# Modulated recurrent mixing block, then two-group top-two mixture of experts

A Trainium2 kernel in raw Bass, and a series of changes to it. Each change is traced through the code, then its result is given.

The first stage walks the tokens in steps of 512, four steps to a batch row, and normalises, projects, scans, adds the residual and routes every token of each step to two experts in each of two groups. The Vector, Scalar, Pool and Tensor engines run separate instruction streams. Counting semaphores order them, and `cnt` gives the count expected through each step. Pool scatters every token's row number and weight into an expert-sorted list in DRAM. The last stage walks that list tile by tile with four weight slots in `wt` and eight gathered input slots in `xg`, and adds the weighted expert outputs into `out`.

## The inputs

The reference program's inputs, by name, type and shape:

~~~text
L0_attn_x: float32 [8, 2048, 512]
L0_attn_time_decay: float32 [512]
L0_attn_time_first: float32 [512]
L0_attn_Wk: float32 [512, 512]
L0_attn_Wv: float32 [512, 512]
L0_attn_Wr: float32 [512, 512]
L0_attn_Wo: float32 [512, 512]
L0_attn_ln_gamma: float32 [512]
L0_attn_ln_beta: float32 [512]
L0_ffn_router_w0: float32 [512, 32]
L0_ffn_wg0: float32 [32, 512, 256]
L0_ffn_wu0: float32 [32, 512, 256]
L0_ffn_wd0: float32 [32, 256, 512]
L0_ffn_router_w1: float32 [512, 32]
L0_ffn_wg1: float32 [32, 512, 256]
L0_ffn_wu1: float32 [32, 512, 256]
L0_ffn_wd1: float32 [32, 256, 512]
L0_c: float32 [8, 512]
L0_wmod: float32 [512, 3072]
~~~

## The kernel

This version passes the check below. Parts that the changes do not touch are left out, as marked.

~~~python
from contextlib import ExitStack
import concourse.bass as bass
import concourse.mybir as mybir
P = 128
F32 = mybir.dt.float32
F32R = mybir.dt.float32r
BF16 = mybir.dt.bfloat16
U32 = mybir.dt.uint32
ALU = mybir.AluOpType
ACT = mybir.ActivationFunctionType
AX_X = mybir.AxisListType.X
EPS = 1e-5
TT = 512
TJ = TT // P
BANK = 512
NBANK = 8
CA1, SA, CB1, SB, GA, GBH = range(6)
PROJ = ((0, 1, 2), (8, 9, 10), (11, 12, 13), (18, 20, 21))
OUTP, RANK, BACKT, LOGIT, FRONTT = 3, 7, 14, 19, 22
GROUPS = 26
def wait(eng, sem, value):
    if isinstance(value, int) and value <= 0:
        return
    eng.wait_ge(sem, value)
def gate(eng, *waits):
    waits = [(sem, value if isinstance(value, int) else eng.to_reg(value)) for sem, value in waits]
    if not isinstance(waits[0][1], int):
        eng.wait_ge(waits[0][0], 1)
    for sem, value in waits:
        wait(eng, sem, value)
def cnt(b, s, per, k):
    if isinstance(b, int):
        return (4 * b + s) * per + k
    return b * (4 * per) + (s * per + k)
def dcnt(b, s, k=1):
    q = 16 * k
    if isinstance(b, int):
        return (2 * b + s // 2 + 1) * q
    return b * (2 * q) + (s // 2 + 1) * q
def jobs_of(s):
    first = (0, 4, 7, 10, 14)
    return range(first[s], first[s + 1])
JOBS = 14
SPLITS = 12
def jn(b, j, per, k):
    if isinstance(b, int):
        return (b * JOBS + j) * per + k
    return b * (JOBS * per) + (j * per + k)
def jout(b, j):
    done = max(j - 2, 0)
    if isinstance(b, int):
        return (b * SPLITS + done) * 32
    return b * (SPLITS * 32) + done * 32
PARTS = ((0, 2048), (1024, 3072), (4096, 5120))
def build(nc, x, vec, wkvr, wo, rw, wex, cT, wmod, out):
    B, T, C = x.shape
    N = B * T
    KC = C // P
    STEPS = N // TT
    SPB = T // TT
    G, E = 2, rw.shape[1] // 2
    GE = G * E
    H = 256
    WROW = KC * 2 * H + (H // P) * C
    ROWS = GE * N // P
    TILES = 2 * N // P + E
    SLOTS = G * TILES
    COLS = -(-SLOTS // P)
# ... lines 69 to 71 left out
    mod_d = nc.dram_tensor("mod_d", (B, 6 * C), F32, kind="Internal").ap()
    h2g_d = nc.dram_tensor("h2g_d", (N + P, 2 * C), F32, kind="Internal").ap()
    list_d = nc.dram_tensor("list_d", ((ROWS + 1) * P, 2), F32, kind="Internal").ap()
    wsp_d = nc.dram_tensor("wsp_d", (GE * P, 2 * WROW), F32, kind="Internal").ap()
    with ExitStack() as whole:
        ident = whole.enter_context(nc.sbuf_tensor("ident", [P, P], F32))
        ps = whole.enter_context(nc.psum_tensor("ps", [P, NBANK, BANK], F32))
        base = whole.enter_context(nc.sbuf_tensor("base", [P, GE], F32))
        first_entry = whole.enter_context(nc.sbuf_tensor("first_entry", [P, GE], F32))
# ... lines 81 to 83 left out
def stage_a(nc, L):
    B, KC, GE, E, G, C = L["B"], L["KC"], L["GE"], L["E"], L["G"], L["C"]
# ... lines 86 to 88 left out
    ROWS = L["ROWS"]
    R = TJ * G
    with ExitStack() as ctx:
        def sb(name, shape, dt=F32):
            return ctx.enter_context(nc.sbuf_tensor(name, shape, dt))
        def sem(name):
            return nc.alloc_semaphore(name)
# ... lines 96 to 178 left out
        x_split = sem("x_split")
        kv_ready, carry, wk_ready, scan = sem("kv_ready"), sem("carry"), sem("wk_ready"), sem("scan")
        wkv_ready = sem("wkv_ready")
        x1_ready = sem("x1_ready")
        b_stats, b_aggr, b_var = sem("b_stats"), sem("b_aggr"), sem("b_var")
# ... lines 184 to 186 left out
        rank_read, base_moved, at_hit, at_sum = sem("rank_read"), sem("base_moved"), sem("at_hit"), sem("at_sum")
        slot_ready, id_ready, w_ready = sem("slot_ready"), sem("id_ready"), sem("w_ready")
        wo_scaled, stg_lo = sem("wo_scaled"), sem("stg_lo")
        def bank(s, q):
            return ps[:, (s * GROUPS + q) % NBANK, :]
        def worked(n, q):
            if n < 0:
                return n == -1 and q >= FRONTT
            behind = 2 if q == RANK else 1 if OUTP <= q < RANK or BACKT <= q < BACKT + KC or q == LOGIT else 0
            return n - behind >= 0 and n - behind < 4 * B
# ... lines 197 to 217 left out
        def _(sp):
            def load_x(b, s):
                row = (b * (4 * TT) + s * TT) if s < 4 else ((b + 1) % B) * (4 * TT) + (s - 4) * TT
                gate(sp, (x1_out, cnt(b, s - 4, 16, 16)), (h2_half, cnt(b, s - 4, 4, 4)))
                sp.dma_start(xin[:, s % 4], xf[bass.ds(row, TT), :].rearrange("(j p) c -> p j c", p=P)
                             ).then_inc(x_in[s % 4], 16)
            def store_x1(b, s):
                wait(sp, x1_ready, cnt(b, s, 4, 4))
                row = b * (4 * TT) + s * TT
                sp.dma_start(out[bass.ds(row, TT), :].rearrange("(j p) c -> p j c", p=P), xin[:, s % 4]
                             ).then_inc(x1_out, 16)
            def store_h2(b, s):
                wait(sp, h2_ready, cnt(b, s, 4, 4))
                row = b * (4 * TT) + s * TT
                sp.dma_start(h2g_d[bass.ds(row, TT), 0:C].rearrange("(j p) c -> p j c", p=P), h2[:]
                             ).then_inc(h2_out, 16)
            def spread_gate(b):
                sp.dma_start(h2g_d[bass.ds(b * (4 * TT), 4 * TT), C:2 * C],
                             mod_d[bass.ds(b, 1), GBH * C:(GBH + 1) * C].to_broadcast([4 * TT, C])
                             ).then_inc(gb_out, 16)
            def load_mod(b, first, n, sem_):
                sp.dma_start(mod[:, first:first + n, :].rearrange("p r c -> p (r c)"),
                             mod_d[bass.ds(b, 1), first * C:(first + n) * C].to_broadcast([P, n * C])
                             ).then_inc(sem_, 16)
            def split_at(b, j):
                e, part = (j - 2) // 3, (j - 2) % 3
                return bass.ds(b * (4 * P) + e * P, P), part
            def stage_out(b, j):
                wait(sp, stg_lo, jn(b, j, 1, 1))
                if j >= 2:
                    rows, part = split_at(b, j)
                    for col, tile in zip(PARTS[part], (shigh[:].bitcast(F32), sraw[:])):
                        sp.dma_start(wsp_d[rows, col:col + 1024], tile).then_inc(stg_out, 16)
# ... lines 251 to 312 left out
            def split3(o, lh, ll, rh, rl, first, last):
                nc.tensor.matmul(o, lh, rh, start=first, stop=False)
                nc.tensor.matmul(o, lh, rl, start=False, stop=False)
                return nc.tensor.matmul(o, ll, rh, start=False, stop=last)
# ... lines 317 to 327 left out
            def back(b, s):
                pe.wait_ge(h2_ready, cnt(b, s - 1, 4, 4))
                for k in range(KC):
                    bank_free(pe, b, s, BACKT + k)
                    for j in range(TJ):
                        last = nc.tensor.transpose(bank(s, BACKT + k)[:, j * P:(j + 1) * P],
                                                   h2[:, j, k * P:(k + 1) * P], ident[:])
                    last.then_inc(backT_done, 1)
# ... lines 336 to 344 left out
            def front(b, s):
                pe.wait_ge(z_ready, cnt(b, s + 1, 4, 4))
                for k in range(KC):
                    bank_free(pe, b, s, FRONTT + k)
                    for j in range(TJ):
                        last = nc.tensor.transpose(bank(s, FRONTT + k)[:, j * P:(j + 1) * P],
                                                   hb[:, j, k * P:(k + 1) * P], ident[:])
                    last.then_inc(frontT_done, 1)
# ... lines 353 to 402 left out
        def _(act):
            def chunk_k(b, s, dc):
                act.wait_ge(proj_done, cnt(b, s, 12, 3 * dc + 1))
                wait(act, kv_ready, cnt(b, s, 4, dc))
                nc.scalar.activation(kb[:], bank(s, PROJ[dc][0]), ACT.Identity,
                                     bias=bias[:, 0, dc:dc + 1]).then_inc(k_biased, 1)
            def chunk_r(b, s, dc):
                act.wait_ge(proj_done, cnt(b, s, 12, 3 * dc + 3))
                wait(act, s_split, cnt(b, s, 4, dc - 1))
                nc.scalar.activation(sg[:, dc % 2, :], bank(s, PROJ[dc][2]), ACT.Sigmoid,
                                     bias=bias[:, 2, dc:dc + 1]).then_inc(r_sig, 1)
            def hi(b, s, dc):
                act.wait_ge(s_ready, cnt(b, s, 4, dc + 1))
                wait(act, out_done, cnt(b, s - 1, 4, 4))
                nc.scalar.copy(sTh[:, dc, :], sg[:, dc % 2, :]).then_inc(s_hi, 1)
# ... lines 418 to 426 left out
            def soften(b, s):
                act.wait_ge(top_kept, cnt(b, s, 2, 2))
                wait(act, w_ready, cnt(b, s - 1, 2, 2))
                nc.scalar.activation(e2[:], d2[:], ACT.Exp).then_inc(exped, 1)
                for r in range(R):
                    nc.scalar.activation(ex[:, r, :], lgt[:, r, :], ACT.Exp, bias=nm[:, r:r + 1],
                                         accum_out=den[:, r:r + 1]).then_inc(exped, 1)
            def turned(b, s):
                for k in range(KC):
                    act.wait_ge(backT_done, cnt(b, s - 1, 4, k + 1))
                    wait(act, logit_done, cnt(b, s - 2, 1, 1))
                    if k == 0 and isinstance(b, int) and b == 0 and s == 1:
                        act.wait_ge(listed, 32)
                    nc.scalar.copy(h2T[:, k, :], bank(s, BACKT + k)).then_inc(h2T_copied, 1)
            def logits(b, s):
                act.wait_ge(logit_done, cnt(b, s - 1, 1, 1))
                wait(act, top_idx, cnt(b, s - 2, 8, 8))
                nc.scalar.copy(lgt[:].rearrange("p r e -> p (r e)"), bank(s, LOGIT)[:, 0:R * E]).then_inc(lg_copied, 1)
            def normed(b, s):
                act.wait_ge(g_nm, cnt(b, s + 1, 1, 1))
                for j in range(TJ):
                    nc.scalar.activation(hb[:, j, :], hb[:, j, :], ACT.Identity,
                                         bias=nmg[:, j:j + 1], scale=rsg[:, j:j + 1]).then_inc(z_ready, 1)
            def front(b, s):
                for k in range(KC):
                    act.wait_ge(frontT_done, cnt(b, s + 1, 4, k + 1))
                    wait(act, proj_done, cnt(b, s, 12, 12))
                    nc.scalar.copy(xTh[:, k, :], bank(s, FRONTT + k)).then_inc(x_hi, 1)
# ... lines 455 to 472 left out
                chunk_k(b, s, 3)
                if back_too:
                    logits(b, s)
                hi(b, s, 2)
                stage_hi(b, jobs[2])
                front(b, s)
                chunk_r(b, s, 3)
                hi(b, s, 3)
                for j in jobs[3:]:
                    stage_hi(b, j)
            normed(0, -1)
            front(0, -1)
            for s in range(4):
                step(0, s, True)
            with act.Fori(1, B) as b:
                for s in range(4):
                    step(b, s, False)
            soften(B, -2)
            turned(B, 0)
            logits(B, 0)
            soften(B, -1)
        @block.gpsimd
        def _(pool):
            def rstd(var_sem, var, per_done, rs, done, b, s):
                pool.wait_ge(var_sem, cnt(b, s, 1, 1))
                wait(pool, per_done, cnt(b, s - 1, 4, 4))
                nc.gpsimd.tensor_tensor(rs[:], var[:], half[:], ALU.pow).then_inc(done, 1)
            def receive(b, s, dc):
                pool.wait_ge(wkv_ready, cnt(b, s, 4, dc + 1))
                pool.wait_ge(r_sig, cnt(b, s, 4, dc + 1))
                nc.gpsimd.tensor_tensor(sg[:, dc % 2, :], sg[:, dc % 2, :], aa[:, dc % 2, :], ALU.mult
                                        ).then_inc(s_ready, 1)
            def scale_wo(b, j):
                if j == 0:
                    pool.wait_ge(ga_in, (b + 1) * 16 if isinstance(b, int) else b * 16 + 16)
                pool.wait_ge(stg_in, jn(b, j, 16, 16))
                half = sraw[:].rearrange("p (k d) -> p k d", k=2)
                nc.gpsimd.tensor_tensor(half, half, mod[:, GA:GA + 1, :].to_broadcast([P, 2, C]),
                                        ALU.mult).then_inc(wo_scaled, 1)
            def stage_lo(b, j):
                pool.wait_ge(stg_hi, jn(b, j, 1, 1))
                if j < 2:
                    dst, high = (t[:, 2 * j:2 * j + 2, :].rearrange("p k d -> p (k d)") for t in (wol, woh))
                else:
                    dst, high = sraw[:].bitcast(F32R), shigh[:]
                nc.gpsimd.tensor_tensor(dst, sraw[:], high.bitcast(F32), ALU.subtract).then_inc(stg_lo, 1)
            def lo(b, s, dc):
                pool.wait_ge(s_hi, cnt(b, s, 4, dc + 1))
                wait(pool, out_done, cnt(b, s - 1, 4, 4))
                nc.gpsimd.tensor_tensor(sTl[:, dc, :], sg[:, dc % 2, :], sTh[:, dc, :].bitcast(F32),
                                        ALU.subtract).then_inc(s_split, 1)
            def scatter(b, s, first, last):
                if first == 0:
                    if isinstance(b, int) and b == 0 and s == 0:
                        pool.wait_ge(listed, 32)
                    gate(pool, (slot_ready, cnt(b, s, 1, 1)), (w_ready, cnt(b, s, 2, 2)), (id_ready, cnt(b, s, 1, 1)))
                for i in range(first, last):
                    nc.gpsimd.indirect_dma_start(
                        out=list_d, out_offset=bass.IndirectOffsetOnAxis(ap=sidx[:, s % 2, i:i + 1], axis=0),
                        in_=pairs[:, s % 2, i, :], in_offset=None).then_inc(scattered[s % 2], 16)
            def step(b, s, first):
                old = not (first and s < 2)
                jobs = list(jobs_of(s))
                rstd(f_var, vaf, h_ready, rsf, f_rstd, b, s + 1)
                if s == 0:
                    scale_wo(b, 0)
                receive(b, s, 0)
                lo(b, s, 0)
                rstd(g_var, vag, z_ready, rsg, g_rstd, b, s + 1)
                if not (first and s == 0):
                    rstd(b_var, vab, h2_ready, rsb, b_rstd, b, s - 1)
                if old:
                    scatter(b, s - 2, 0, 5)
                stage_lo(b, jobs[0])
                receive(b, s, 1)
                if old:
                    scatter(b, s - 2, 5, 7)
                lo(b, s, 1)
                if s == 0:
                    scale_wo(b, 1)
                if old:
                    scatter(b, s - 2, 7, 10)
                stage_lo(b, jobs[1])
                receive(b, s, 2)
                if old:
                    scatter(b, s - 2, 10, 12)
                lo(b, s, 2)
                stage_lo(b, jobs[2])
                if old:
                    scatter(b, s - 2, 12, 16)
                receive(b, s, 3)
                lo(b, s, 3)
                for j in jobs[3:]:
                    stage_lo(b, j)
            rstd(f_var, vaf, h_ready, rsf, f_rstd, 0, 0)
            rstd(g_var, vag, z_ready, rsg, g_rstd, 0, 0)
            for s in range(4):
                step(0, s, True)
            with pool.Fori(1, B) as b:
                for s in range(4):
                    step(b, s, False)
            rstd(b_var, vab, h2_ready, rsb, b_rstd, B, -1)
            scatter(B, -2, 0, 16)
            scatter(B, -1, 0, 16)
            pool.wait_ge(scattered[0], 2 * B * 16 * 16)
            pool.wait_ge(scattered[1], 2 * B * 16 * 16)
        @block.vector
        def _(dve):
            V = nc.vector
            def norm_front(b, s, part):
                u = s % 4
                if part == 0:
                    dve.wait_ge(x_in[u], 16 * (b + s // 4 + 1) if isinstance(b, int) else b * 16 + (s // 4 + 1) * 16)
                    for j in range(TJ):
                        wait(dve, f_aggr, cnt(b, s - 1, 4, 4))
                        V.bn_stats(stf[:, j, :], xin[:, u, j, :]).then_inc(f_stats, 1)
                    for j in range(TJ):
                        gate(dve, (f_stats, cnt(b, s, 4, j + 1)),
                             (f_var, cnt(b, s - 1, 1, 1)), (h_half, cnt(b, s - 1, 4, 4)))
                        V.bn_aggr(mvf[:, j, :], stf[:, j, :]).then_inc(f_aggr, 1)
                    dve.wait_ge(f_aggr, cnt(b, s, 4, 4))
                    wait(dve, f_rstd, cnt(b, s - 1, 1, 1))
                    V.tensor_scalar(vaf[:], mvf[:, :, 1], EPS, None, ALU.add).then_inc(f_var, 1)
                elif part == 1:
                    if s % 4 == 0:
                        row = b + s // 4
                        dve.wait_ge(modf_in, 16 * (row + 1) if isinstance(b, int) else b * 16 + (s // 4 + 1) * 16)
                    wait(dve, frontT_done, cnt(b, s - 1, 4, 4))
                    for j in range(TJ):
                        V.scalar_tensor_tensor(out=hb[:, j, :], in0=xin[:, u, j, :], scalar=mvf[:, j, 0:1],
                                               in1=mod[:, CA1, :], op0=ALU.subtract, op1=ALU.mult).then_inc(h_half, 1)
                elif part == 2:
                    dve.wait_ge(f_rstd, cnt(b, s, 1, 1))
                    for j in range(TJ):
                        dve.wait_ge(h_half, cnt(b, s, 4, j + 1))
                        V.scalar_tensor_tensor(out=hb[:, j, :], in0=hb[:, j, :], scalar=rsf[:, j:j + 1],
                                               in1=mod[:, SA, :], op0=ALU.mult, op1=ALU.add).then_inc(h_ready, 1)
                    for j in range(TJ):
                        dve.wait_ge(h_ready, cnt(b, s, 4, j + 1))
                        wait(dve, g_aggr, cnt(b, s - 1, 4, 4))
                        V.bn_stats(stg[:, j, :], hb[:, j, :]).then_inc(g_stats, 1)
                    for j in range(TJ):
                        gate(dve, (g_stats, cnt(b, s, 4, j + 1)),
                             (g_var, cnt(b, s - 1, 1, 1)), (g_nm, cnt(b, s - 1, 1, 1)))
                        V.bn_aggr(mvg[:, j, :], stg[:, j, :]).then_inc(g_aggr, 1)
                    dve.wait_ge(g_aggr, cnt(b, s, 4, 4))
                    wait(dve, g_rstd, cnt(b, s - 1, 1, 1))
                    V.tensor_scalar(vag[:], mvg[:, :, 1], EPS, None, ALU.add).then_inc(g_var, 1)
                else:
                    dve.wait_ge(g_rstd, cnt(b, s, 1, 1))
                    wait(dve, z_ready, cnt(b, s - 1, 4, 4))
                    V.scalar_tensor_tensor(out=nmg[:], in0=mvg[:, :, 0], scalar=-1.0, in1=rsg[:],
                                           op0=ALU.mult, op1=ALU.mult).then_inc(g_nm, 1)
            def split_x(b, s):
                for k in range(KC):
                    dve.wait_ge(x_hi, cnt(b, s + 1, 4, k + 1))
                    V.tensor_tensor(xTl[:, k, :], bank(s, FRONTT + k), xTh[:, k, :].bitcast(F32),
                                    ALU.subtract).then_inc(x_split, 1)
            def chunk(b, s, dc):
                u = dc % 2
                dve.wait_ge(k_biased, cnt(b, s, 4, dc + 1))
                dve.wait_ge(proj_done, cnt(b, s, 12, 3 * dc + 2))
                wait(dve, wkv_ready, cnt(b, s, 4, dc))
                V.scalar_tensor_tensor(out=kv[:], in0=bank(s, PROJ[dc][1]), scalar=bias[:, 1, dc:dc + 1],
                                       in1=kb[:], op0=ALU.add, op1=ALU.mult).then_inc(kv_ready, 1)
                wait(dve, wkv_ready, cnt(b, s, 4, dc))
                wait(dve, totaled, cnt(b, s, 4, dc))
                if s == 0:
                    V.memset(cs[:, 0:1], 0.0).then_inc(carry, 1)
                else:
                    V.tensor_copy(cs[:, 0:1], total[:, dc:dc + 1]).then_inc(carry, 1)
                dve.wait_ge(kv_ready, cnt(b, s, 4, dc + 1))
                wait(dve, scan, cnt(b, s, 4, dc))
                V.scalar_tensor_tensor(out=wk[:], in0=kv[:], scalar=gs[:, dc, s:s + 1],
                                       in1=pw[:, dc, :], op0=ALU.mult, op1=ALU.mult).then_inc(wk_ready, 1)
                dve.wait_ge(wk_ready, cnt(b, s, 4, dc + 1))
                dve.wait_ge(carry, cnt(b, s, 4, dc + 1))
                V.tensor_tensor_scan(cs[:, 1:TT + 1], ones[:, 0:1].to_broadcast([P, TT]), wk[:],
                                     cs[:, 0:1], ALU.mult, ALU.add).then_inc(scan, 1)
                dve.wait_ge(scan, cnt(b, s, 4, dc + 1))
                V.tensor_copy(total[:, dc:dc + 1], cs[:, TT:TT + 1]).then_inc(totaled, 1)
                wait(dve, s_ready, cnt(b, s, 4, dc - 1))
                V.scalar_tensor_tensor(out=aa[:, u, :], in0=kv[:], scalar=tfc[:, dc:dc + 1],
                                       in1=cs[:, 0:TT], op0=ALU.mult, op1=ALU.add).then_inc(wkv_ready, 1)
            def residual(b, s):
                u = s % 4
                for j in range(TJ):
                    dve.wait_ge(out_done, cnt(b, s, 4, j + 1))
                    V.tensor_tensor(xin[:, u, j, :], bank(s + 1, OUTP + j), xin[:, u, j, :],
                                    ALU.add).then_inc(x1_ready, 1)
                    dve.wait_ge(x1_ready, cnt(b, s, 4, j + 1))
                    wait(dve, b_aggr, cnt(b, s - 1, 4, 4))
                    V.bn_stats(stb[:, j, :], xin[:, u, j, :]).then_inc(b_stats, 1)
                for j in range(TJ):
                    gate(dve, (b_stats, cnt(b, s, 4, j + 1)),
                         (b_var, cnt(b, s - 1, 1, 1)), (h2_half, cnt(b, s - 1, 4, 4)))
                    V.bn_aggr(mvb[:, j, :], stb[:, j, :]).then_inc(b_aggr, 1)
                dve.wait_ge(b_aggr, cnt(b, s, 4, 4))
                wait(dve, b_rstd, cnt(b, s - 1, 1, 1))
                V.tensor_scalar(vab[:], mvb[:, :, 1], EPS, None, ALU.add).then_inc(b_var, 1)
            def modulate(b, s):
                if s == 0:
                    dve.wait_ge(modb_in, (b + 1) * 16 if isinstance(b, int) else b * 16 + 16)
                wait(dve, h2_out, cnt(b, s - 1, 16, 16))
                wait(dve, backT_done, cnt(b, s - 1, 4, 4))
                for j in range(TJ):
                    V.scalar_tensor_tensor(out=h2[:, j, :], in0=xin[:, s % 4, j, :], scalar=mvb[:, j, 0:1],
                                           in1=mod[:, CB1, :], op0=ALU.subtract, op1=ALU.mult).then_inc(h2_half, 1)
                dve.wait_ge(b_rstd, cnt(b, s, 1, 1))
                for j in range(TJ):
                    dve.wait_ge(h2_half, cnt(b, s, 4, j + 1))
                    V.scalar_tensor_tensor(out=h2[:, j, :], in0=h2[:, j, :], scalar=rsb[:, j:j + 1],
                                           in1=mod[:, SB, :], op0=ALU.mult, op1=ALU.add).then_inc(h2_ready, 1)
            def topk(b, s):
                for r in range(R):
                    if r == 0:
                        gate(dve, (lg_copied, cnt(b, s, 1, 1)),
                             (top_idx, cnt(b, s - 1, 8, 8)), (top_kept, cnt(b, s - 1, 2, 2)))
                    V.max(m8[:, r, :], lgt[:, r, :]).then_inc(top_max, 1)
                for r in range(R):
                    gate(dve, (top_max, cnt(b, s, 8, r + 1)), (idx_f, cnt(b, s - 1, 1, 1)))
                    V.max_index(i8[:, r, :], m8[:, r, :], lgt[:, r, :]).then_inc(top_idx, 1)
                wait(dve, exped, cnt(b, s - 1, 9, 9))
# ... lines 696 to 711 left out
            def place(b, s):
# ... lines 713 to 727 left out
                wv = pairs[:, u, :, 1].rearrange("p (r k) -> p r k", k=2)
                V.reciprocal(wv[:, :, 0], den[:]).then_inc(w_ready, 1)
                dve.wait_ge(at_hit, cnt(b, s, 1, 1))
                wait(dve, slot_ready, cnt(b, s - 1, 1, 1))
                V.tensor_reduce(slf[:], hit[:], AX_X, ALU.add).then_inc(at_sum, 1)
                dve.wait_ge(w_ready, cnt(b, s, 2, 1))
                V.tensor_tensor(wv[:, :, 1], e2[:], wv[:, :, 0], ALU.mult).then_inc(w_ready, 1)
                V.tensor_scalar(pairs[:, u, :, 0], pairs[:, u, :, 0], 2.0 * TT, None, ALU.add).then_inc(id_ready, 1)
                dve.wait_ge(at_sum, cnt(b, s, 1, 1))
                V.tensor_copy(sidx[:, u, :].rearrange("p (r k) -> p k r", k=2), slf[:]).then_inc(slot_ready, 1)
            def step(b, s, first):
                norm_front(b, s + 1, 1)
# ... lines 740 to 770 left out
def setup(nc, L, A):
    B, KC, C, E, GE = L["B"], L["KC"], L["C"], L["E"], L["GE"]
# ... lines 773 to 784 left out
    ORDER = (SA, CA1, GA, SB, CB1, GBH)
    with ExitStack() as ctx:
        def sem(name):
            return nc.alloc_semaphore(name)
# ... lines 789 to 815 left out
        @block.gpsimd
        def _(pool):
            g = nc.gpsimd
            g.memset(ident[:], 0.0).then_inc(filled, 1)
# ... lines 820 to 834 left out
            g.iota(iota[:], [[1, E]], base=0, channel_multiplier=0, allow_small_or_imprecise_dtypes=True)
            pool.wait_ge(filled, 2)
            g.affine_select(out=ident[:], in_=ident[:], compare_op=ALU.not_equal, fill=1.0, base=0,
                            pattern=[[-1, P]], channel_multiplier=1)
# ... lines 839 to 841 left out
        def _(act):
            act.wait_ge(small_in, 80)
            nc.scalar.activation(tdc[:], tdc[:], ACT.Sigmoid).then_inc(sig, 1)
            nc.scalar.activation(tfc[:], tfc[:], ACT.Sigmoid).then_inc(sig, 1)
            nc.scalar.activation(csig, cin, ACT.Sigmoid).then_inc(sig, 1)
            for w in range(3):
                act.wait_ge(scaled, KC * (w + 1))
                nc.scalar.copy(wTh[:, w], raw[w]).then_inc(hi, 1)
# ... lines 850 to 869 left out
        def _(dve):
            V = nc.vector
            n = [0]
            def link(ins):
                n[0] += 1
                ins.then_inc(chain, 1)
                dve.wait_ge(chain, n[0])
# ... lines 877 to 917 left out
def stage_c(nc, L):
    KC, C, H, N, E, GE, G, B = L["KC"], L["C"], L["H"], L["N"], L["E"], L["GE"], L["G"], L["B"]
    ROWS, TILES, SLOTS, COLS = L["ROWS"], L["TILES"], L["SLOTS"], L["COLS"]
    ps, ident, base, first_entry = L["ps"], L["ident"], L["base"], L["first_entry"]
    h2g_d, list_d, wsp_d, wex, out = L["h2g_d"], L["list_d"], L["wsp_d"], L["wex"][1], L["out"]
    HC = H // P
    GU = 2 * KC * 2 * H
    W = 4
    RING = 8
    NIT = SLOTS // 8
    PER = TILES // W
    with ExitStack() as ctx:
        def sb(name, shape, dt=F32):
            return ctx.enter_context(nc.sbuf_tensor(f"c_{name}", shape, dt))
        def sem(name):
            return ctx.enter_context(nc.semaphore(f"c_{name}"))
# ... lines 934 to 944 left out
        place = sb("place", [P, COLS])
        past = sb("past", [P, COLS, GE])
        ended = sb("ended", [P, COLS, GE])
        eidx = sb("eidx", [P, COLS])
        began = sb("began", [P, COLS])
        lim = sb("lim", [P, COLS])
        over = sb("over", [P, COLS])
        row = sb("row", [P, COLS])
        rowu = sb("rowu", [P, COLS], U32)
        lists = sb("lists", [P, COLS, P, 2])
        idx = sb("idx", [P, COLS * P], U32)
        ws = sb("ws", [P, COLS * P])
        eord = sb("eord", [1, COLS * P], U32)
        wt = sb("wt", [P, W, 2 * KC * 2 * H + 2 * HC * C], F32R)
        xg = sb("xg", [P, RING, 2 * C])
        xh = sb("xh", [P, 2, KC, P], F32R)
        xl = sb("xl", [P, 2, KC, P], F32R)
        sil = sb("sil", [P, 2, H])
        hh = sb("hh", [P, 2, H])
        hTh = sb("hTh", [P, 2, HC, P], F32R)
        hTl = sb("hTl", [P, 2, HC, P], F32R)
        yo = sb("yo", [P, 4, C])
        wc = sb("wc", [P, 4])
        stg = sb("stg", [P, 1024])
        sgh = sb("sgh", [P, 1024], F32R)
        numbered, chain, listed, l_in = sem("numbered"), sem("chain"), sem("listed"), sem("l_in")
        t_done, t_idx, t_ws, t_exp = sem("t_done"), sem("t_idx"), sem("t_ws"), sem("t_exp")
        w_gu, w_d = ([sem(f"{n}{u}") for u in range(W)] for n in ("w_gu", "w_d"))
        x_in = [sem(f"x_in{r}") for r in range(RING)]
        xT_done, gu_done, hT_done, y_done = sem("xT_done"), sem("gu_done"), sem("hT_done"), sem("y_done")
        x_hi, x_lo, silu, h_ready, h_hi, h_lo = (sem(n) for n in ("x_hi", "x_lo", "silu", "h_ready", "h_hi", "h_lo"))
        wc_ready, y_ready, added = sem("wc_ready"), sem("y_ready"), sem("added")
        stg_in, stg_hi, stg_lo, stg_out = sem("stg_in"), sem("stg_hi"), sem("stg_lo"), sem("stg_out")
        def cp(it, s, k=1):
            return it * 8 + (s + k)
        def rnd(it, s, w):
            return it * (8 // w * 16) + (s // w + 1) * 16
        def job(it, k, per=1):
            return it * (3 * per) + (k + 1) * per
        block = ctx.enter_context(nc.Block())
        @block.sync
        def _(sp):
            def expert(n):
                return sp.value_load(eord[0:1, bass.ds(n, 1)], min_val=0, max_val=GE - 1)
            def weights(it, s):
                u = s % W
                n = it * 8 + s
                e = expert(n)
                loads = ((w_gu[u], gu_done, 0, GU), (w_d[u], y_done, GU, GU + 2 * HC * C))
                if isinstance(n, int) and n < W:
                    for sem_, _, a, z in loads:
                        sp.dma_start(wt[:, u, a:z].bitcast(F32), wsp_d[bass.ds(e * P, P), a:z]).then_inc(sem_, 16)
                    return
                for sem_, used, a, z in loads:
                    gate(sp, (used, cp(it, s - W)))
                    old = expert(n - W)
                    with sp.If_ne(sp.to_reg(e), sp.to_reg(old)):
                        sp.dma_start(wt[:, u, a:z].bitcast(F32), wsp_d[bass.ds(e * P, P), a:z]).then_inc(sem_, 16)
                    with sp.Else():
                        sp.sem_inc(sem_, 16)
            def split_in(it, k):
                rows = bass.ds(it * P, P)
                wait(sp, stg_out, job(it, k - 1, 32))
                sp.dma_start(stg[:], wex[rows, k * 1024:(k + 1) * 1024]).then_inc(stg_in, 16)
            def split_out(it, k):
                rows = bass.ds(it * P + E * P, P)
                sp.wait_ge(stg_lo, job(it, k))
                for col, tile in zip(PARTS[k], (sgh[:].bitcast(F32), stg[:])):
                    sp.dma_start(wsp_d[rows, col:col + 1024], tile).then_inc(stg_out, 16)
            def turn(it, splitting):
                for s in range(8):
                    if splitting and s in (0, 3, 6):
                        split_in(it, s // 3)
                    weights(it, s)
                    if splitting and s in (2, 5, 7):
                        split_out(it, s // 3)
            sp.wait_ge(t_exp, 1)
            turn(0, True)
            with sp.Fori(1, E) as it:
                turn(it, True)
            sp.wait_ge(stg_out, E * 3 * 32)
            with sp.Fori(E, NIT) as it:
                turn(it, False)
            for u in range(W):
                sp.wait_ge(w_gu[u], 16 * (SLOTS // W))
                sp.wait_ge(w_d[u], 16 * (SLOTS // W))
        @block.gpsimd
        def _(pool):
            def gather(n):
                nc.gpsimd.indirect_dma_start(
                    out=xg[:, n % RING, :], out_offset=None, in_=h2g_d,
                    in_offset=bass.IndirectOffsetOnAxis(ap=idx[:, n:n + 1], axis=0)).then_inc(x_in[n % RING], 16)
            nc.gpsimd.iota(slot[:], [[P, COLS]], base=0, channel_multiplier=1).then_inc(numbered, 1)
            list_rows = list_d.rearrange("(r n) c -> r (n c)", n=P)
            pool.wait_ge(listed, 1)
            for c in range(COLS):
                nc.gpsimd.indirect_dma_start(
                    out=lists[:, c].rearrange("p n c -> p (n c)"), out_offset=None, in_=list_rows,
                    in_offset=bass.IndirectOffsetOnAxis(ap=rowu[:, c:c + 1], axis=0)).then_inc(l_in, 16)
            pool.wait_ge(t_idx, 1)
            for n in range(RING):
                gather(n)
            for n in range(SLOTS):
                pool.wait_ge(y_ready, n + 1)
                if n > 0:
                    pool.wait_ge(added, 16 * n)
                nc.gpsimd.indirect_dma_start(
                    out=out, out_offset=bass.IndirectOffsetOnAxis(ap=idx[:, n:n + 1], axis=0),
                    in_=yo[:, n % 4, :], in_offset=None, compute_op=ALU.add).then_inc(added, 16)
                if n + RING < SLOTS:
                    gather(n + RING)
            pool.wait_ge(added, 16 * SLOTS)
        @block.tensor
        def _(pe):
            def split3(o, lh, ll, rh, rl, first, last):
                nc.tensor.matmul(o, lh, rh, start=first, stop=False)
                nc.tensor.matmul(o, lh, rl, start=False, stop=False)
                return nc.tensor.matmul(o, ll, rh, start=False, stop=last)
            def turn_x(it, s):
                r = s % RING
                pe.wait_ge(x_in[r], rnd(it, s, RING))
                wait(pe, x_lo, cp(it, s - 2))
                for k in range(KC):
                    last = nc.tensor.transpose(ps[:, 4 + s % 2, k * P:(k + 1) * P],
                                               xg[:, r, k * P:(k + 1) * P], ident[:])
                last.then_inc(xT_done, 1)
            def gate_up(it, s):
                u, v = s % W, s % 2
                pe.wait_ge(x_lo, cp(it, s))
                pe.wait_ge(w_gu[u], rnd(it, s, W))
                wait(pe, h_ready, cp(it, s - 2))
                for k in range(KC):
                    hi, lo = (wt[:, u, a + k * 2 * H:a + (k + 1) * 2 * H] for a in (0, GU // 2))
                    last = split3(ps[:, v, :], xh[:, v, k, :], xl[:, v, k, :], hi, lo, k == 0, k == KC - 1)
                last.then_inc(gu_done, 1)
            def turn_h(it, s):
                v = s % 2
                pe.wait_ge(h_ready, cp(it, s))
                wait(pe, h_lo, cp(it, s - 2))
                for q in range(HC):
                    last = nc.tensor.transpose(ps[:, 2 + v, q * P:(q + 1) * P], hh[:, v, q * P:(q + 1) * P], ident[:])
                last.then_inc(hT_done, 1)
            def down(it, s):
                u, v = s % W, s % 2
                pe.wait_ge(h_lo, cp(it, s))
                pe.wait_ge(w_d[u], rnd(it, s, W))
                wait(pe, y_ready, cp(it, s - 2))
                for q in range(HC):
                    hi, lo = (wt[:, u, a + q * C:a + (q + 1) * C] for a in (GU, GU + HC * C))
# ... lines 1094 to 1120 left out
        def _(act):
            def swish(it, s):
                act.wait_ge(gu_done, cp(it, s))
                wait(act, h_ready, cp(it, s - 2))
                nc.scalar.activation(sil[:, s % 2, :], ps[:, s % 2, 0:H], ACT.Silu).then_inc(silu, 1)
            def xhi(it, s):
                act.wait_ge(xT_done, cp(it, s))
                wait(act, gu_done, cp(it, s - 2))
                nc.scalar.copy(xh[:, s % 2].rearrange("p k t -> p (k t)"), ps[:, 4 + s % 2, :]).then_inc(x_hi, 1)
            def hhi(it, s):
                act.wait_ge(hT_done, cp(it, s))
                wait(act, y_done, cp(it, s - 2))
                nc.scalar.copy(hTh[:, s % 2].rearrange("p q t -> p (q t)"), ps[:, 2 + s % 2, 0:H]).then_inc(h_hi, 1)
            def weight(it, s):
                wait(act, y_ready, cp(it, s - 4))
                nc.scalar.copy(wc[:, s % 4:s % 4 + 1], ws[:, bass.ds(it * 8 + s, 1)]).then_inc(wc_ready, 1)
            def stage_hi(it, k):
                act.wait_ge(stg_in, job(it, k, 16))
                nc.scalar.copy(sgh[:], stg[:]).then_inc(stg_hi, 1)
# ... lines 1140 to 1158 left out
        def _(dve):
            V = nc.vector
            n = [0]
            def link(ins):
                n[0] += 1
                ins.then_inc(chain, 1)
                dve.wait_ge(chain, n[0])
# ... lines 1166 to 1205 left out
                def flat(k):
                    return ps[:, 2 * k:2 * k + 2, :].rearrange("p a b -> p (a b)")[:, 0:COLS * P]
# ... lines 1208 to 1213 left out
            def hidden(it, s):
                v = s % 2
                dve.wait_ge(silu, cp(it, s))
                wait(dve, hT_done, cp(it, s - 2))
                V.tensor_tensor(hh[:, v, :], ps[:, v, H:2 * H], sil[:, v, :], ALU.mult).then_inc(h_ready, 1)
            def xlo(it, s):
                dve.wait_ge(x_hi, cp(it, s))
                V.tensor_tensor(xl[:, s % 2].rearrange("p k t -> p (k t)"), ps[:, 4 + s % 2, :],
                                xh[:, s % 2].rearrange("p k t -> p (k t)").bitcast(F32), ALU.subtract).then_inc(x_lo, 1)
            def hlo(it, s):
                dve.wait_ge(h_hi, cp(it, s))
                V.tensor_tensor(hTl[:, s % 2].rearrange("p q t -> p (q t)"), ps[:, 2 + s % 2, 0:H],
                                hTh[:, s % 2].rearrange("p q t -> p (q t)").bitcast(F32), ALU.subtract).then_inc(h_lo, 1)
            def weigh(it, s):
                dve.wait_ge(y_done, cp(it, s))
                dve.wait_ge(wc_ready, cp(it, s))
                wait(dve, added, (it * 8 + (s - 3)) * 16)
                V.scalar_tensor_tensor(out=yo[:, s % 4, :], in0=ps[:, 6 + s % 2, :], scalar=wc[:, s % 4:s % 4 + 1],
                                       in1=xg[:, s % RING, C:2 * C], op0=ALU.mult, op1=ALU.mult).then_inc(y_ready, 1)
            def stage_lo(it, k):
                dve.wait_ge(stg_hi, job(it, k))
                V.tensor_tensor(stg[:].bitcast(F32R), stg[:], sgh[:].bitcast(F32), ALU.subtract).then_inc(stg_lo, 1)
# ... lines 1236 to 1256 left out
def kernel(**inputs):
# ... lines 1258 to 1262 left out
    E, C, H = a["L0_ffn_wg0"].shape
    KC, HC = C // P, H // P
    def experts(i):
        wg, wu = (a[f"L0_ffn_{n}{i}"].reshape(E, KC, P, H) for n in ("wg", "wu"))
        gu = np.stack([wg, wu], axis=3).transpose(0, 2, 1, 3, 4).reshape(E * P, KC * 2 * H)
        wd = a[f"L0_ffn_wd{i}"].reshape(E, HC, P, C).transpose(0, 2, 1, 3).reshape(E * P, HC * C)
        return np.concatenate([gu, wd], axis=1)
# ... lines 1270 to 1283 left out
    t = {n: nc.dram_tensor(n, v.shape, mybir.dt.from_np(v.dtype), kind="ExternalInput").ap()
         for n, v in arrays.items()}
    out = nc.dram_tensor("out", (x.shape[0] * x.shape[1] + P, C), mybir.dt.from_np(x.dtype), kind="ExternalOutput").ap()
# ... lines 1287 to 1291 left out
~~~

## The check

Each version is built for the chip and then run in the instruction-level simulator with its race detector on. The run must end, and the outputs must be finite and agree with the reference within bounds. A version can fail by a data race (a PSUM bank conflict among them), a semaphore race, a deadlock, NaN or inf, wrong values, a read of memory that it has not written, or a refusal by the build. The simulator fills memory that was never written with NaN and refuses most reads of bytes that still belong to an earlier tile.

## Change 1, to the kernel above

~~~diff
--- before.py
+++ after.py
@@ -523,9 +523,11 @@
                                         ALU.subtract).then_inc(s_split, 1)
             def scatter(b, s, first, last):
                 if first == 0:
+                    pool.wait_ge(slot_ready, cnt(b, s, 1, 1))
+                    pool.wait_ge(w_ready, cnt(b, s, 2, 2))
+                    pool.wait_ge(id_ready, cnt(b, s, 1, 1))
                     if isinstance(b, int) and b == 0 and s == 0:
                         pool.wait_ge(listed, 32)
-                    gate(pool, (slot_ready, cnt(b, s, 1, 1)), (w_ready, cnt(b, s, 2, 2)), (id_ready, cnt(b, s, 1, 1)))
                 for i in range(first, last):
                     nc.gpsimd.indirect_dma_start(
                         out=list_d, out_offset=bass.IndirectOffsetOnAxis(ap=sidx[:, s % 2, i:i + 1], axis=0),
@@ -995,9 +997,9 @@
                     for sem_, _, a, z in loads:
                         sp.dma_start(wt[:, u, a:z].bitcast(F32), wsp_d[bass.ds(e * P, P), a:z]).then_inc(sem_, 16)
                     return
+                old = expert(n - W)
                 for sem_, used, a, z in loads:
-                    gate(sp, (used, cp(it, s - W)))
-                    old = expert(n - W)
+                    sp.wait_ge(used, cp(it, s - W))
                     with sp.If_ne(sp.to_reg(e), sp.to_reg(old)):
                         sp.dma_start(wt[:, u, a:z].bitcast(F32), wsp_d[bass.ds(e * P, P), a:z]).then_inc(sem_, 16)
                     with sp.Else():
~~~

In `scatter` the change replaces `gate` with three plain waits ahead of the `listed` wait, and in `weights` it replaces `gate` with `sp.wait_ge` and computes `old` once before the loop. Two things are to be checked: whether `scatter` issues no DMA before the `sidx` and `pairs` it reads are complete, and whether `old` and `e` hold the right experts at both `If_ne` tests.

`scatter` reads `sidx[:, s % 2, i:i + 1]` and `pairs[:, s % 2, i, :]`. In `place`, the copy into `sidx` adds 1 to `slot_ready`, two instructions on the weight column of `pairs` add 1 each to `w_ready`, and one on the id column adds 1 to `id_ready`. Step (0, 0) is awaited at 1, 2 and 1. In the `Fori`, `s - 2 = -2` gives 4b - 1, 8b - 2 and 4b - 1, the totals through that step. The Trainium skill's page "DMA: Bandwidth & Descriptors" puts a DMA's wait on the issuing sequencer before dispatch, so no DMA leaves early. The `listed` wait after them only adds a condition.

`expert` reads `eord`, guarded by `sp.wait_ge(t_exp, 1)` before the first `turn`. The waits in the loop are on `gu_done` and `y_done`, which do not guard `eord`, so `old` is the same ahead of them. Slot `u = s % W` repeats every 4 tiles, so tile n - 4 held it, and neither branch alters `e` or `old`. Both tests compare the right experts.

Verdict: it passes the check.

Result: the version passed the check.

## Change 2, on top of change 1

~~~diff
--- before.py
+++ after.py
@@ -634,7 +634,7 @@
                 u = dc % 2
                 dve.wait_ge(k_biased, cnt(b, s, 4, dc + 1))
                 dve.wait_ge(proj_done, cnt(b, s, 12, 3 * dc + 2))
-                wait(dve, wkv_ready, cnt(b, s, 4, dc))
+                wait(dve, wk_ready, cnt(b, s, 4, dc))
                 V.scalar_tensor_tensor(out=kv[:], in0=bank(s, PROJ[dc][1]), scalar=bias[:, 1, dc:dc + 1],
                                        in1=kb[:], op0=ALU.add, op1=ALU.mult).then_inc(kv_ready, 1)
                 wait(dve, wkv_ready, cnt(b, s, 4, dc))
~~~

The change makes the write of `kv` in `chunk` wait on `wk_ready` instead of `wkv_ready`, at the same count. Two things are to be checked: whether the previous chunk's read of `kv` for `aa` is ordered before `kv` is overwritten, and whether the remaining `wkv_ready` wait still orders that chunk's read of `cs` before the write of `cs[:, 0:1]`.

`chunk` issues six Vector instructions, into `kv`, `cs[:, 0:1]`, `wk`, `cs[:, 1:TT + 1]`, `total` and `aa`. The third and the sixth read `kv`; they increment `wk_ready` and `wkv_ready`. At dc = 2 of step (0, 0) the write of `kv` waits for `wk_ready` at 2, which chunk 1's third instruction meets. `k_biased` comes from `chunk_k`, whose `kv_ready` wait at 2 reaches only chunk 1's first instruction, and `proj_done` counts finished projections. Inside chunk 1 the furthest wait is on `scan`, the fourth; its `s_ready` wait has count 0 and is skipped. None of these covers the sixth. The Trainium skill's page "VectorE: DVE Perf Modes" calls the gap between Vector instructions start-to-start, not a data-visibility fence. So the write of `kv` races with the read `in0=kv[:]` for `aa`.

The remaining `wait(dve, wkv_ready, cnt(b, s, 4, dc))` stands before the `memset` of `cs[:, 0:1]`. At 2 it covers chunk 1's sixth instruction, which reads `cs[:, 0:TT]`, so `cs` is ordered. It stands behind the write of `kv` and cannot order that one.

Verdict: it fails with a data race.

Result: the version failed with a data race.

~~~text
RaceCondition: Single-core race (core 0)
WRITE(kv) without proper synchronization with prior op READ(kv) which is DVE instruction #125, but this WRITE is only synchronized with DVE instructions through #123.
Prior Instruction I-5146 : DVE TensorScalarPtr out=[dt.float32@aa_set+512:[[1024, 128], [1, 512]]] in=[dt.float32@kv_set:[[512, 128], [1, 512]], dt.float32@tfc_set+1:[[4, 128], [1, 1]], dt.float32@cs_set:[[513, 128], [1, 512]]] op0=AluOpType.mult reverse0=False op1=AluOpType.add reverse1=False apply_transpose=False is_tensor_scalar_addr=False is_scalar_tensor_tensor=True is_tensor_tensor_scan=False negate_second_output=False  update:S[wkv_ready]++1
[cut]
~~~

## Change 3, to the kernel above

~~~diff
--- before.py
+++ after.py
@@ -632,7 +632,7 @@
                 u = dc % 2
                 dve.wait_ge(k_biased, cnt(b, s, 4, dc + 1))
                 dve.wait_ge(proj_done, cnt(b, s, 12, 3 * dc + 2))
-                wait(dve, wkv_ready, cnt(b, s, 4, dc))
+                wait(dve, wk_ready, cnt(b, s, 4, dc))
                 V.scalar_tensor_tensor(out=kv[:], in0=bank(s, PROJ[dc][1]), scalar=bias[:, 1, dc:dc + 1],
                                        in1=kb[:], op0=ALU.add, op1=ALU.mult).then_inc(kv_ready, 1)
                 wait(dve, wkv_ready, cnt(b, s, 4, dc))
~~~

In `chunk`, the wait before the instruction that writes `kv` now names `wk_ready` where it named `wkv_ready`, with the count unchanged. Two things are to be checked: whether the `wk_ready` count covers the previous chunk's read of `kv` into `wk`, and whether that chunk's later read of `kv` into `aa` is complete before the new `kv` is written.

The read of `kv` into `wk` is the third of the six Vector instructions in `chunk`, and it increments `wk_ready` once. Before the write of `kv` at dc = 2 of step (0, 0), `cnt(0, 0, 4, 2)` is 2, and chunk 1's third instruction supplies the second increment. That first read is complete when the wait passes.

The sixth instruction reads `kv` again, as `in0=kv[:]` for `aa`, and increments `wkv_ready`. It comes after the `wk` instruction, the scan and the copy into `total`, so `wk_ready` can be 2 while it is still reading. The other waits ahead of the new `kv` are `k_biased`, raised by `chunk_k` behind `kv_ready` at 2, and `proj_done`, raised by matmuls. Chunk 1's wait on `scan` reaches the fourth instruction only, and its `s_ready` count of 0 is skipped. The `wkv_ready` wait that remains stands after the write of `kv`. Both instructions share the Vector queue, but issue order is not completion, so the new `kv` is written with no semaphore ordering it behind the read for `aa`: a data race.

Verdict: it fails with a data race.

Result: the version failed with a data race.

~~~text
RaceCondition: Single-core race (core 0)
WRITE(kv) without proper synchronization with prior op READ(kv) which is DVE instruction #125, but this WRITE is only synchronized with DVE instructions through #123.
Prior Instruction I-5150 : DVE TensorScalarPtr out=[dt.float32@aa_set+512:[[1024, 128], [1, 512]]] in=[dt.float32@kv_set:[[512, 128], [1, 512]], dt.float32@tfc_set+1:[[4, 128], [1, 1]], dt.float32@cs_set:[[513, 128], [1, 512]]] op0=AluOpType.mult reverse0=False op1=AluOpType.add reverse1=False apply_transpose=False is_tensor_scalar_addr=False is_scalar_tensor_tensor=True is_tensor_tensor_scan=False negate_second_output=False  update:S[wkv_ready]++1
[cut]
~~~
